# A change to a kernel

A Trainium2 kernel in raw Bass. Each change is traced through the code before it is run; then its result is given, and at the end why.

## The inputs

From the reference program:

~~~python
kernel_name = 'mk_vit_tower_d2_tok_img768_r4_2e4bf3'
~~~

The reference program's inputs, by name, type and shape:

~~~text
x: float32 [16, 3, 96, 96]
L0_tok_ln1_g: float32 [768]
L0_tok_ln1_b: float32 [768]
L0_tok_W_lin: float32 [768, 192]
L0_tok_b_lin: float32 [192]
L0_tok_ln2_g: float32 [192]
L0_tok_ln2_b: float32 [192]
L0_tok_pos_embedding: float32 [1, 37, 192]
L0_tok_cls_token: float32 [1, 1, 192]
L0_attn_W_in: float32 [192, 768]
L0_attn_W_x: float32 [384, 128]
L0_attn_W_dt: float32 [384, 384]
L0_attn_b_dt: float32 [384]
L0_attn_A_log: float32 [64]
L0_attn_D: float32 [384]
L0_attn_W_out: float32 [384, 192]
L0_ffn_gate_weight: float32 [8, 192]
L0_ffn_w1: float32 [8, 192, 768]
L0_ffn_b1: float32 [8, 768]
L0_ffn_w2: float32 [8, 768, 192]
L0_ffn_b2: float32 [8, 192]
L1_attn_w_qkv: float32 [192, 576]
L1_attn_w_out: float32 [192, 192]
L1_attn_b_out: float32 [192]
L1_attn_ln_g: float32 [192]
L1_attn_ln_b: float32 [192]
L1_ffn_Wg: float32 [192, 8]
L1_ffn_W1: float32 [8, 192, 384]
L1_ffn_b1: float32 [8, 384]
L1_ffn_W2: float32 [8, 384, 192]
L1_ffn_b2: float32 [8, 192]
~~~

## The kernel

This version passes the check below. Parts that the changes do not touch are left out, as marked.

~~~python
import math
from contextlib import ExitStack
import concourse.bass as bass
from concourse import mybir
ALU = mybir.AluOpType
ACT = mybir.ActivationFunctionType
F32 = mybir.dt.float32
FR = mybir.dt.float32r
BF16 = mybir.dt.bfloat16
I32 = mybir.dt.int32
AX_X = mybir.AxisListType.X
B, CH, IMG, PATCH = 16, 3, 96, 16
G = IMG // PATCH
N = G * G
T = N + 1
TOK = B * T
D = 192
P = 96
K = D // P
PD = CH * PATCH * PATCH
DI = 2 * D
KI = DI // P
NS = 64
E = 8
NH, HD = 12, 16
# ... lines 26 to 31 left out
HALVES = ((0, TOK // 2), (TOK // 2, TOK))
def halves(x):
    return x.rearrange("p (i f) -> p i f", i=2)
ROW_BLIN, ROW_LN2G, ROW_LN2B, ROW_BDT, ROW_D = 0, 2, 4, 6, 10
ROW_BOUT, ROW_LNG, ROW_LNB, ROW_GW, ROW_CLS, ROW_POS = 14, 16, 18, 20, 36, 38
NROWS = ROW_POS + 2 * T
# ... lines 38 to 48 left out
def layer_norm_pe(pe, s, x, sq, over, width):
# ... lines 50 to 54 left out
    for p in range(2):
        pe.wait_ge(s["squared"], s["base"] + p + 1)
# ... lines 57 to 61 left out
    for p in range(2):
        pe.wait_ge(s["rstd"], s["base"] + p + 1)
# ... lines 64 to 68 left out
def layer_norm_act(act, s, xc, sq, eps, width):
    act.activation(s["first"][:, :], eps[:, :], ACT.Sqrt)
    for p in range(2):
        act.wait_ge(s["centred"], s["base"] + p + 1)
        act.activation(piece(sq, width, p), piece(xc, width, p), ACT.Square).then_inc(s["squared"], 1)
    for p in range(2):
        act.wait_ge(s["var"], s["base"] + p + 1)
        act.activation(s["rstd_q"][:, p, 0:width // 8], s["bank"](2 + p)[:, 0:width // 8], ACT.Sqrt,
                       bias=eps[:, :]).then_inc(s["std"], 1)
def layer_norm_dve(dve, s, x, xc, out, width):
    n, q = width // 2, width // 8
    for p in range(2):
        dve.wait_ge(s["mean"], s["base"] + p + 1)
        mean = s["bank"](p)[0:P, 0:n].rearrange("p (j i) -> p j i", j=4)
        dve.tensor_tensor(piece(xc, width, p), piece(x, width, p), mean.unsqueeze(1).to_broadcast([P, K, 4, q]),
                          ALU.subtract).then_inc(s["centred"], 1)
    for p in range(2):
        dve.wait_ge(s["std"], s["base"] + p + 1)
        dve.reciprocal(s["rstd_q"][:, p, 0:q], s["rstd_q"][:, p, 0:q]).then_inc(s["rstd"], 1)
    for p in range(2):
        dve.wait_ge(s["spread"], s["base"] + p + 1)
        dve.tensor_tensor(piece(out, width, p), piece(xc, width, p),
                          rstd_spread(s, width, p).unsqueeze(1).to_broadcast([P, K, 4, q]),
                          ALU.mult).then_inc(s["out"], 1)
def build_tower(nc, A, out):
    with ExitStack() as whole:
        def sem(name):
            return whole.enter_context(nc.semaphore(name))
        def sb_in(ctx, tag=""):
            return lambda name, shape, dt=F32: ctx.enter_context(nc.sbuf_tensor(tag + name, shape, dt))
        sb = sb_in(whole)
        PS = whole.enter_context(nc.psum_tensor("PS", [128, 8 * BANK], F32))
        def bank(i, n=1):
            return PS[:, i * BANK:(i + n) * BANK]
# ... lines 103 to 109 left out
        V = sb("V", [P, NROWS])
        VB = sb("VB", [128, NROWS_B])
# ... lines 112 to 115 left out
        norm = dict(layer_norm_sems(sem), first=sb("first_sqrt", [128, 1]), rstd_q=sb("rstd_q", [128, 2, TOK // 8]),
# ... lines 117 to 124 left out
        build_moe(nc, A, sem, sb_in, bank, locals(), layer=0)
        build_attention(nc, A, sem, sb_in, bank, locals())
        build_moe(nc, A, sem, sb_in, bank, locals(), layer=1, out=out)
def build_tokens(nc, A, sem, sb_in, bank, g):
    h, ident, over, ones, eps, V, VB = (g[n] for n in ("h", "ident", "over", "ones", "eps", "V", "VB"))
# ... lines 130 to 136 left out
    with ExitStack() as ctx:
        sb = sb_in(ctx)
        img = sb("img", [B * G, CH, PATCH, G, PATCH])
        normed = sb("normed", [B * G, G, CH * PATCH, PATCH])
        rows = sb("rows", [NROWS, P])
# ... lines 142 to 177 left out
        with nc.Block() as block:
# ... lines 179 to 193 left out
            def _(pool):
# ... lines 195 to 203 left out
                pool.affine_select(out=ident[:, :], in_=ident[:, :], compare_op=ALU.not_equal, fill=1.0,
                                   base=0, pattern=[[-1, 128]], channel_multiplier=1).then_inc(s_ident, 1)
# ... lines 206 to 208 left out
            def _(act):
                for name, row, n in (("L0_tok_b_lin", ROW_BLIN, 2), ("L0_tok_ln2_g", ROW_LN2G, 2),
# ... lines 211 to 213 left out
                    act.dma_start(rows[row:row + n, :], A[name].rearrange("(r p) -> r p", p=P)).then_inc(s_rows, 16)
# ... lines 215 to 232 left out
                act.activation(rstd1[:, :], mv[:, :, 1], ACT.Sqrt, bias=eps[0:B * G, :]).then_inc(s_pstd, 1)
# ... lines 234 to 240 left out
                for p, (a, b) in enumerate(pieces):
                    for m in range(K):
                        act.wait_ge(s_lin, 2 * p + m + 1)
                        act.activation(y0[:, m, a:b], bank(4 + 2 * m + p)[0:P, 0:b - a], ACT.Identity,
                                       bias=V[:, ROW_BLIN + m:ROW_BLIN + m + 1]).then_inc(s_y0, 1)
                layer_norm_act(act, L, xc, sq, eps, NP)
                act.wait_ge(L["out"], L["base"] + 2)
                for k in range(K):
                    act.activation(y0[:, k, :], y1[:, k, :], ACT.Identity,
                                   bias=V[:, ROW_LN2B + k:ROW_LN2B + k + 1],
                                   scale=V[:, ROW_LN2G + k:ROW_LN2G + k + 1]).then_inc(s_aff, 1)
            @block.tensor
            def _(pe):
                pe.wait_ge(s_ident, 1)
                pe.wait_ge(s_rows, 15 * 16)
                pe.transpose(bank(7)[0:P, 0:NROWS], rows[:, :], ident[0:NROWS, 0:NROWS]).then_inc(s_vecT, 1)
# ... lines 257 to 290 left out
            def _(dve):
# ... lines 292 to 302 left out
                def normalize(n):
                    dve.tensor_scalar(normed[:, n, :, :], flat[:, :, n, :], mv[:, n, 0:1], rstd1[:, n:n + 1],
                                      ALU.subtract, ALU.mult).then_inc(s_norm, 1)
                def copy_patches(i):
# ... lines 307 to 309 left out
                    dve.tensor_scalar(xT[:, p, j, :], turned(i), col_1[:, c, u:u + 1], col_1[:, c, 2 + u:3 + u],
                                      ALU.mult, ALU.add).then_inc(s_pTd, 1)
# ... lines 312 to 314 left out
                dve.tensor_copy(V[:, :], bank(7)[0:P, 0:NROWS]).then_inc(s_vec, 1)
# ... lines 316 to 326 left out
                dve.tensor_tensor(cp[:, :], V[:, ROW_CLS:ROW_CLS + K], pos[:, :, 0], ALU.add).then_inc(s_cls, 1)
                dve.wait_ge(s_cls, 1)
                for k in range(K):
# ... lines 330 to 332 left out
                    dve.tensor_tensor(hv[:, :, 1:T].rearrange("p b (g n) -> p b g n", n=G),
                                      y0[:, k, :].rearrange("p (n b g) -> p b g n", n=G, b=B),
                                      pos[:, k, 1:T].rearrange("p (g n) -> p g n", n=G).unsqueeze(1).to_broadcast([P, B, G, G]),
                                      ALU.add)
def build_scan_block(nc, A, sem, sb_in, bank, g):
    h, ident, over, ones, eps, V = (g[n] for n in ("h", "ident", "over", "ones", "eps", "V"))
    xn, xc, sq = (g[n] for n in ("xn", "xc", "sq"))
    GRP = P // 4
    COLS = GRP * T
    STEPS = DI // 2 // GRP
    ROWS = 3 * KI
    C4 = STEPS // 2
    HC = COLS // 2
    CG, CT = 4, 10
    TP = CG * CT
    TILES = CT * 33
    HT = TOK // 2
    HB = B // 2
    ALL = B * STEPS
# ... lines 352 to 376 stand in the diff
        def within_states(i, at, *shape):
            n = math.prod(shape)
            flat = hs[0:P, i, :, :, :].rearrange("p f t c -> p (f t c)")[:, at:at + n]
# ... lines 380 to 383 left out
        w_b = within_states(0, KI * DI, KI, 2, NS)
        w_c = within_states(0, KI * (DI + 2 * NS), KI, 2, NS)
        v, e, xp = (within_states(1, i * KI * TOK, KI, TOK) for i in range(3))
        dt = e
        l = silu
        dtx = l
        s_w = sem("scan_weights")
        s_wout = sem("wout_loaded")
        s_sel = sem("sel_set")
# ... lines 393 to 396 left out
        s_xpa = sem("x_copied_act")
# ... lines 398 to 401 left out
        s_dtc = sem("dt_chain")
        s_hi = sem("part_hi")
        s_r1 = sem("part_r1")
        s_mid = sem("part_mid")
        s_lo = sem("part_lo")
        s_bc = sem("bc_copied")
# ... lines 408 to 417 stand in the diff
        s_u = sem("u_ready")
        s_sc = sem("scanned")
        s_y = sem("y_summed")
# ... lines 421 to 425 left out
        s_oa = sem("scan_out_added")
        OUT_FROM = 13
        OUT_BANK = 2 * ((ALL - 3) % 3)
        DONE_EARLY = B - 2
        L = dict(g["norm"], base=LN_SCAN)
# ... lines 431 to 436 stand in the diff
            return 4 * (piece - 1) + link
        def decay_ps(n):
            return bank(2 * (n % 3), 2)[:, BANK - HC:BANK + HC]
        def from_one(eng, s, count):
            if count > 0:
                eng.wait_ge(s, count)
# ... lines 443 to 449 stand in the diff
            @block.sync
            def _(sp):
                sp.dma_start(w_in[:, :, :], A["L0_attn_W_in"].rearrange("(k p) d -> p k d", p=P)).then_inc(s_w, 16)
                sp.dma_start(w_dt, A["L0_attn_W_dt"].rearrange("(k p) d -> p k d", p=P)).then_inc(s_w, 16)
                wx = A["L0_attn_W_x"].rearrange("(k p) d -> p k d", p=P)
                for u in range(2):
                    sp.dma_start(a_neg[u * NS:(u + 1) * NS, :],
                                 A["L0_attn_A_log"].rearrange("(n a) -> n a", a=1)).then_inc(s_w, 16)
                    sp.dma_start(w_b[:, :, u, :], wx[:, :, 0:NS]).then_inc(s_w, 16)
                    sp.dma_start(w_c[:, :, u, :], wx[:, :, NS:2 * NS]).then_inc(s_w, 16)
# ... lines 460 to 510 stand in the diff
                def project_x(p, m):
                    a, b = HALVES[p]
                    for k in range(K):
# ... lines 514 to 516 left out
                def project_dt(p, i):
                    a, b = HALVES[p]
                    m = ORDER[i]
                    for k in range(KI):
                        mm = pe.matmul(half_bank(i, p)[0:P], w_dt[:, k, m * P:(m + 1) * P], xp[:, k, a:b],
                                       start=(k == 0), stop=(k == KI - 1))
                    mm.then_inc(s_pj, 1)
                def project_bc(p, which):
                    a, b = HALVES[p]
                    pe.wait_ge(s_v, 2 * p + which + 1)
                    w = (w_b, w_c)[which]
                    for k in range(KI):
                        mm = pe.matmul(half_bank(2 * p + which, 0), w[:, k, :, :].rearrange("p u n -> p (u n)"), xp[:, k, a:b],
                                       start=(k == 0), stop=(k == KI - 1))
                    mm.then_inc(s_pj, 1)
# ... lines 532 to 539 stand in the diff
                    mm.then_inc(s_pj, 1)
# ... lines 541 to 558 stand in the diff
                        pe.wait_ge(s_sc, STEPS * (b + 1))
                        pe.wait_ge(s_cb, 3 * b + 3)
                        from_one(pe, s_yd, b)
                    for i in range(first, last):
                        for q in range(CG):
                            t = q * CT + i
                            if t < T:
                                at = q * TILES + 32 * i
                                mm = pe.matmul(bank(Y_BANK)[32 * q:32 * q + 32, 0:DI // 2],
                                               c_diag[:, b % 2, at:at + 32], hs[:, b % 2, :, t, :],
# ... lines 569 to 571 left out
                def turn_y(b):
                    pe.wait_ge(s_yc, b + 1)
                    for c in range(2):
# ... lines 575 to 592 stand in the diff
                    a, b = first * T, last * T
                    at = a - TOK // 2
                    for m in range(K):
                        for k in range(KI):
                            mm = pe.matmul(bank(OUT_BANK + m)[0:P, at:at + b - a], w_out[:, k, m * P:(m + 1) * P],
                                           yT[:, k, a:b], start=(k == 0), stop=(k == KI - 1))
                    mm.then_inc(s_po, 1)
                pe.wait_ge(s_w, 8 * 16)
                pe.wait_ge(L["out"], L["base"] + 2)
# ... lines 602 to 607 left out
                pe.wait_ge(s_xpa, KI)
                for i in range(KI):
                    project_dt(1, i)
                for p in range(2):
                    for which in range(2):
# ... lines 613 to 619 stand in the diff
                    if n + 1 < ALL:
                        spread(n + 1)
                    if b >= 1 and 1 <= c < len(ROUNDS):
# ... lines 623 to 631 stand in the diff
                project_last(B // 2, DONE_EARLY)
                sums(B - 1, 0, CT)
                turn_y(B - 1)
                project_last(DONE_EARLY, B)
            @block.scalar
            def _(act):
                layer_norm_act(act, L, xc, sq, eps, TOK)
                act.wait_ge(s_w, 8 * 16)
                act.activation(a_neg[:, :], a_neg[:, :], ACT.Exp).then_inc(s_ae, 1)
                act.wait_ge(s_ae, 1)
                act.mul(a_neg[:, :], a_neg[:, :], -1.0).then_inc(s_ae, 1)
                def copy_x(m):
                    a, b = HALVES[1]
                    act.wait_ge(s_pj, PX + KI + m + 1)
                    act.copy(xp[:, m, a:b], half_bank(m, 1)[0:P]).then_inc(s_xpa, 1)
                def softplus_in(p, i):
                    (a, b), m, piece = HALVES[p], ORDER[i], KI * p + i + 1
# ... lines 649 to 651 left out
                    act.activation(e[:, m, a:b], e[:, m, a:b], ACT.Exp, scale=-1.0).then_inc(s_soft, 1)
# ... lines 653 to 658 left out
                def part_hi(p, i):
                    (a, b), m, piece = HALVES[p], ORDER[i], KI * p + i + 1
                    act.wait_ge(s_dtc, dt_chain(FIRST, piece))
                    act.copy(parts[:, 0, m, a:b], dt[:, m, a:b]).then_inc(s_hi, 1)
                def part_mid(p, i):
                    (a, b), m, piece = HALVES[p], ORDER[i], KI * p + i + 1
                    act.wait_ge(s_r1, piece)
                    act.copy(parts[:, 1, m, a:b], v[:, m, a:b]).then_inc(s_mid, 1)
                def copy_bc(p, which):
                    a, b = HALVES[p]
                    act.wait_ge(s_pj, PBC + 2 * p + which + 1)
                    act.copy((Bs, Cs)[which][:, a:b], half_bank(2 * p + which, 0)).then_inc(s_bc, 1)
                def copy_b(b):
                    act.wait_ge(s_bc, 2 * (b // HB) + 2)
                    from_one(act, s_u, STEPS * (b - 1))
                    act.copy(bb[:, b % 2, :], Bs[:, b * T:(b + 1) * T]).then_inc(s_cb, 1)
                def copy_c(b):
                    from_one(act, s_y, b - 1)
                    for u in range(2):
                        diag = c_diag[u * NS:(u + 1) * NS, b % 2, :].rearrange("p (t x) -> p t x", x=33)
                        act.copy(diag[:, :, u * CT],
                                 Cs[u * NS:(u + 1) * NS, b * T:b * T + TP]).then_inc(s_cb, 1)
                def copy_y(b):
                    act.wait_ge(s_y, b + 1)
                    act.copy(y_tok[:, b % 2, :].rearrange("p (c f) -> p f c", c=STEPS),
                             bank(Y_BANK)[:, 0:DI // 2].rearrange("p (f c) -> p f c", c=STEPS)).then_inc(s_yc, 1)
                def copy_z(job):
                    p, m = divmod(job, KI)
# ... lines 687 to 698 stand in the diff
                    softplus_in(0, i)
                for i in range(KI):
                    softplus_ln(0, i)
                for i in range(KI):
                    softplus_in(1, i)
                    part_hi(0, i)
# ... lines 705 to 721 stand in the diff
                    act.wait_ge(s_pdt, n + 1)
                    d = decay_ps(n).rearrange("p (f t) -> p f t", t=T)[:, :, 1:T]
                    act.activation(d, d, ACT.Exp, scale=a_neg[:, 0:1]).then_inc(s_da, 1)
                    if c == 5 and b >= 1:
                        copy_y(b - 1)
                    if c == 2:
# ... lines 728 to 751 stand in the diff
                            sv = sel[32 * q:32 * q + ROWS, :, half * NS:(half + 1) * NS]
                            pool.affine_select(out=sv, in_=sv, compare_op=ALU.not_equal, fill=1.0,
                                               base=-(part * KI + 2 * half), pattern=[[-1, 2], [0, NS]],
                                               channel_multiplier=1).then_inc(s_sel, 1)
                        n += 2
                        pool.wait_ge(s_sel, n)
                pool.memset(c_diag[:, :, :], 0.0).then_inc(s_cz, 1)
                pool.memset(Cs[:, TOK:], 0.0).then_inc(s_cz, 1)
# ... lines 760 to 781 stand in the diff
                    gate_y(b)
            @block.vector
            def _(dve):
                layer_norm_dve(dve, L, h, xc, xn, TOK)
                def bias_dt(p, i):
                    (a, b), m = HALVES[p], ORDER[i]
                    dve.wait_ge(s_pj, PDT + KI * p + i + 1)
                    dve.tensor_scalar(v[:, m, a:b], half_bank(i, p)[0:P], V[:, ROW_BDT + m:ROW_BDT + m + 1], None,
                                      ALU.add).then_inc(s_v, 1)
                def correct(p, i):
                    (a, b), m, piece = HALVES[p], ORDER[i], KI * p + i + 1
                    dve.wait_ge(s_soft, soft(ONE, piece))
                    dve.scalar_tensor_tensor(e[:, m, a:b], l[:, m, a:b], -1.0, e[:, m, a:b],
                                             ALU.add, ALU.subtract).then_inc(s_cor, 1)
                def finish_dt(p, i):
                    (a, b), m, piece = HALVES[p], ORDER[i], KI * p + i + 1
                    dve.wait_ge(s_ln, piece)
                    dve.tensor_tensor(l[:, m, a:b], l[:, m, a:b], e[:, m, a:b], ALU.subtract).then_inc(s_dtc, 1)
                    dve.wait_ge(s_dtc, dt_chain(SUM, piece))
                    dve.scalar_tensor_tensor(dt[:, m, a:b], v[:, m, a:b], 0.0, l[:, m, a:b],
                                             ALU.max, ALU.add).then_inc(s_dtc, 1)
                    dve.wait_ge(s_dtc, dt_chain(DT, piece))
                    dve.tensor_tensor(dtx[:, m, a:b], dt[:, m, a:b], xp[:, m, a:b], ALU.mult).then_inc(s_dtc, 1)
                    dve.wait_ge(s_dtc, dt_chain(DTX, piece))
                    dve.memset(dt[:, m, a:b].rearrange("p (b t) -> p b t", t=T)[:, :, 0:1], 0.0).then_inc(s_dtc, 1)
                def rest_of_dt(p, i):
                    (a, b), m, piece = HALVES[p], ORDER[i], KI * p + i + 1
                    dve.wait_ge(s_hi, piece)
                    dve.tensor_tensor(v[:, m, a:b], dt[:, m, a:b], parts[:, 0, m, a:b], ALU.subtract).then_inc(s_r1, 1)
                def part_lo(p, i):
                    (a, b), m, piece = HALVES[p], ORDER[i], KI * p + i + 1
                    dve.wait_ge(s_mid, piece)
                    dve.tensor_tensor(parts[:, 2, m, a:b], v[:, m, a:b], parts[:, 1, m, a:b], ALU.subtract).then_inc(s_lo, 1)
                def add_first(m):
                    a, b = HALVES[0]
                    dve.wait_ge(s_po, m + 1)
                    dve.tensor_tensor(h[:, m, a:b], h[:, m, a:b], bank(7)[0:P, 0:b - a], ALU.add).then_inc(s_oa, 1)
# ... lines 819 to 826 left out
                for m in range(KI):
                    dve.wait_ge(s_pj, PX + m + 1)
                    dve.tensor_copy(xp[:, m, a:b], half_bank(m, 0)[0:P]).then_inc(s_xp, 1)
# ... lines 830 to 841 left out
                        part_lo(0, i - 2)
                rest_of_dt(0, KI - 1)
                part_lo(0, KI - 2)
# ... lines 845 to 852 stand in the diff
                        rest_of_dt(1, i - 1)
                    if i >= 2:
                        part_lo(1, i - 2)
# ... lines 856 to 858 left out
                dve.wait_ge(s_pj, PZ)
                dve.wait_ge(s_cz, 3)
                for n in range(ALL):
# ... lines 862 to 875 stand in the diff
                dve.tensor_tensor(h[:, :, a:b], h[:, :, a:b], halves(bank(OUT_BANK, 2))[0:P, :, 0:b - a], ALU.add)
def build_attention(nc, A, sem, sb_in, bank, g):
    h, ident, over, ones, eps, V = (g[n] for n in ("h", "ident", "over", "ones", "eps", "V"))
# ... lines 879 to 881 left out
    STEPS = B // 2
    TQ = 64
    with ExitStack() as ctx:
        sb = sb_in(ctx)
        q = sb("q", [128, NG, B, TQ])
        keys = sb("keys", [128, NG, B, HG, T])
# ... lines 888 to 894 left out
        s_z = sem("att_zeroed")
# ... lines 896 to 921 left out
        with nc.Block() as block:
            @block.gpsimd
            def _(pool):
                pool.memset(keys[:, :, :, :, :], 0.0).then_inc(s_z, 1)
                pool.memset(q[:, :, :, T:TQ], 0.0).then_inc(s_z, 1)
                pool.memset(v[:, :, :, HD:32], 0.0).then_inc(s_z, 1)
                for r in range(STEPS):
                    pn = pr[:, r % 2, :].rearrange("p (n t) -> p n t", n=NH)
                    pool.wait_ge(s_rc, r + 1)
                    pool.tensor_tensor(pn, pn, sm[:, r % 2, :].unsqueeze(2).to_broadcast([128, NH, T]), ALU.mult).then_inc(s_pr, 1)
            @block.tensor
            def _(pe):
# ... lines 934 to 943 left out
                pe.wait_ge(L["out"], L["base"] + 2)
# ... lines 945 to 958 left out
                pe.wait_ge(s_z, 3)
# ... lines 960 to 973 left out
                def heads(r):
# ... lines 975 to 977 left out
                    for n in range(NH):
                        for u in range(2):
                            at = slice(TQ * u, TQ * (u + 1))
# ... lines 981 to 1014 left out
            def _(act):
                layer_norm_act(act, L, xc, sq, eps, TOK)
                for n in range(2 * NG):
# ... lines 1018 to 1021 left out
                    else:
                        if n == NG:
                            act.wait_ge(s_z, 1)
# ... lines 1025 to 1027 left out
                def exp(r):
                    act.wait_ge(s_sub, r + 1)
                    act.activation(pr[:, r % 2, :], pr[:, r % 2, :], ACT.Exp, scale=HD ** -0.5).then_inc(s_exp, 1)
# ... lines 1031 to 1057 left out
                for m in range(K):
                    for p, (a, b) in enumerate(HALVES):
                        act.wait_ge(s_y, 2 * m + p + 1)
                        act.activation(y[:, m, a:b], bank(4 + 2 * m + p)[0:P, 0:b - a], ACT.Identity,
                                       bias=V[:, ROW_BOUT + m:ROW_BOUT + m + 1]).then_inc(s_ye, 1)
                layer_norm_act(act, L2, xc, sq, eps, TOK)
                act.wait_ge(L2["out"], L2["base"] + 2)
                for k in range(K):
                    act.activation(y[:, k, :], y[:, k, :], ACT.Identity, bias=V[:, ROW_LNB + k:ROW_LNB + k + 1],
                                   scale=V[:, ROW_LNG + k:ROW_LNG + k + 1]).then_inc(s_af, 1)
            @block.vector
            def _(dve):
                layer_norm_dve(dve, L, h, xc, xn, TOK)
                def shift(r):
                    s = r % 2
                    sv = bank(s)[:, 0:NH * T].rearrange("p (n t) -> p n t", n=NH)
                    pv = pr[:, s, :].rearrange("p (n t) -> p n t", n=NH)
                    dve.wait_ge(s_s, r + 1)
                    dve.tensor_reduce(mx[:, s, :], sv, AX_X, ALU.max).then_inc(s_mx, 1)
# ... lines 1077 to 1079 left out
                    dve.tensor_tensor(pv, sv, mx[:, s, :].unsqueeze(2).to_broadcast([128, NH, T]), ALU.subtract).then_inc(s_sub, 1)
# ... lines 1081 to 1087 left out
                for c in range(NG):
                    dve.wait_ge(s_z, 1)
# ... lines 1090 to 1112 left out
def build_moe(nc, A, sem, sb_in, bank, g, layer, out=None):
    h, ident, over, ones, eps, V, VB = (g[n] for n in ("h", "ident", "over", "ones", "eps", "V", "VB"))
# ... lines 1115 to 1124 left out
    LAST = TOK - 4 * 128
    NB2 = 3
    with ExitStack() as ctx:
        sb = sb_in(ctx, f"{tag}_")
# ... lines 1129 to 1207 left out
        with nc.Block() as block:
# ... lines 1209 to 1242 left out
            def _(pool):
# ... lines 1244 to 1250 left out
                for c, fill in ((0, 0.0), (1, -1.0)):
                    pool.affine_select(out=valid[:, c:c + 1], in_=valid[:, c:c + 1], compare_op=ALU.is_ge, fill=fill,
                                       base=LAST - 1, pattern=[[0, 1]], channel_multiplier=-1).then_inc(s_pad, 1)
                if layer == 0:
# ... lines 1255 to 1261 left out
                    pool.affine_select(out=tri[:, :], in_=ones[0:E, 0:E], compare_op=ALU.is_ge, fill=0.0,
                                       base=-1, pattern=[[1, E]], channel_multiplier=-1).then_inc(s_pad, 1)
# ... lines 1264 to 1266 left out
                for s in range(2):
                    pool.wait_ge(s_w1[s], 48)
                    pool.wait_ge(s_whi, s + 1)
                    pool.tensor_tensor(w1_p[s][1][:, :], w1[s][:, 0, :], w1_p[s][0][:, 0, :].bitcast(F32),
                                       ALU.subtract).then_inc(s_spa, 1)
                    pool.wait_ge(s_spa, s + 1)
                    up = w1_p[s][0][64:128, 1, :]
                    pool.tensor_tensor(up, w1[s][64:128, 1, :], up.bitcast(F32), ALU.subtract).then_inc(s_sp1, 1)
# ... lines 1275 to 1604 left out
~~~

## The check

Each version is built for the chip and then run in the instruction-level simulator with its race detector on. The run must end, and the outputs must be finite and agree with the reference within bounds. A version can fail by a data race, a semaphore race, a deadlock, NaN or inf, wrong values, a read of memory that it has not written, or a refusal by the build. The simulator fills memory that was never written with NaN and refuses most reads of bytes that still belong to an earlier tile.

## Change 1, to the kernel above

~~~diff
--- before.py
+++ after.py
@@ -352,25 +352,30 @@
     ROUNDS = (0, 3, 6, 8, CT)
     ORDER = (0, 2, 1, 3)
     XR = 64
-    Z_FROM, SILU_AT, GATES_FROM = 6, 10 * STEPS + 2, 11
+    BY_DMA = STEPS - 2
+    XC = BY_DMA * GRP - P
+    NX = 2 * (STEPS - BY_DMA)
+    Z_FROM, GATES_FROM = 2, 6
+    SILU_AT = (6 * STEPS + 2, 10 * STEPS + 2)
     bc_d = nc.dram_tensor("bc_rows", [B, ROWS, P, T], BF16).ap()
     x_d = nc.dram_tensor("x_rows", [B, KI, P, T], F32).ap()
+    xr_d = nc.dram_tensor("x_part_rows", [B, 6, P - XC, T], BF16).ap()
     with ExitStack() as ctx:
         sb = sb_in(ctx)
         sel = sb("sel", [128, 2, 128], BF16)
-        sel_x = sb("sel_x", [XR + KI, 128])
+        sel_x = sb("sel_x", [XR + 6, 128], BF16)
         a_neg = sb("a_neg", [128, 1])
         Bs = sb("Bs", [128, TOK])
         Cs = sb("Cs", [128, TOK + TP - T])
         c_diag = sb("c_diag", [128, 2, CG * TILES])
         parts = sb("parts", [P, 3, KI, TOK], BF16)
+        x_parts = sb("x_parts", [P, 3, 2, TOK], BF16)
         xs = sb("xs", [128, STEPS, COLS])
         silu = sb("silu", [P, KI, TOK])
         yT = sb("yT", [P, KI, TOK + TP - T])
         w_out = sb("w_out", [P, KI, D])
         w_in = sb("w_in", [P, K, 2 * DI])
-        rows = sb("rows_bc", [32 + ROWS, 2, C4, HC], BF16)
-        xr = sb("x_short", [XR + KI, 2, HC])
+        rows = sb("rows_bc", [XR + 6, 2, C4, HC], BF16)
         hs = sb("hs", [128, 2, GRP, T, STEPS])
         y_tok = sb("y_tok", [128, 2, DI // 2])
         bb = sb("bb", [128, 2, T])
@@ -408,10 +413,12 @@
         s_z = sem("z_and_silu")
         s_xw = [sem("x_stored_first"), sem("x_stored_last")]
         s_px = sem("x_spread")
-        s_xc = sem("x_short_copied")
+        s_xc = sem("x_spread_copied")
+        s_xs = sem("x_parts_chain")
         s_wr = [sem("rows_stored_0"), sem("rows_stored_1")]
         s_rd = [sem("rows_loaded_0"), sem("rows_loaded_1")]
-        s_x = [sem(f"x_loaded_{j}") for j in range(STEPS // 2)]
+        s_rx = [sem("x_rows_loaded_0"), sem("x_rows_loaded_1")]
+        s_x = [sem(f"x_loaded_{j}") for j in range(BY_DMA // 2)]
         s_cb = sem("b_and_c_copied")
         s_pdt = sem("dt_spread")
         s_da = sem("decay_ready")
@@ -431,6 +438,7 @@
         PX, PDT, PBC, PZ = 0, 2 * KI, 4 * KI, 4 * KI + 4
         ABS, EXP, ONE = range(1, 4)
         SUM, DT, DTX, FIRST = range(1, 5)
+        HI, R1, MID, LO = range(1, 5)
         def soft(link, piece):
             return 3 * (piece - 1) + link
         def dt_chain(link, piece):
@@ -443,7 +451,13 @@
         Y_BANK, JOB_BANK = 6, 7
         def z_job(n):
             b, c = divmod(n, STEPS)
-            return 2 * (b - Z_FROM) + c // 6 if Z_FROM <= b < Z_FROM + KI and c in (4, 6) else None
+            return b - Z_FROM if Z_FROM <= b < Z_FROM + 2 * KI and c == 6 else None
+        def x_jobs(n):
+            b, c = divmod(n, STEPS)
+            return [i for i in range(NX) if c == ((2, 3, 4, 4), (0, 1, 2, 3))[b > 0][i]]
+        def z_copied(b):
+            jobs = max(0, min(b - Z_FROM, 2 * KI))
+            return jobs + (jobs > KI)
         def half_bank(i, p):
             return bank(KI * p + i)[:, 0:HT]
         with nc.Block() as block:
@@ -460,51 +474,71 @@
                 sp.dma_start(w_out[:, :, :], A["L0_attn_W_out"].rearrange("(k p) d -> p k d", p=P)).then_inc(s_wout, 16)
                 def store_x(p, i):
                     m = ORDER[i]
+                    n = XC if m % 2 else P
                     sp.wait_ge(s_dtc, dt_chain(DTX, KI * p + i + 1))
-                    sp.dma_start(x_d[HB * p:HB * (p + 1), m, :, :].rearrange("b p t -> p b t"),
-                                 dtx[:, m, HT * p:HT * (p + 1)].rearrange("p (b t) -> p b t", t=T)).then_inc(s_xw[i // 2], 16)
+                    sp.dma_start(x_d[HB * p:HB * (p + 1), m, 0:n, :].rearrange("b p t -> p b t"),
+                                 dtx[0:n, m, HT * p:HT * (p + 1)].rearrange("p (b t) -> p b t", t=T)).then_inc(s_xw[i // 2], 16)
                 def store_rows(b):
                     sp.wait_ge(s_lo, KI * (b // HB + 1))
                     sp.dma_start(bc_d[b].rearrange("r p t -> p r t"),
                                  parts[:, :, :, b * T:(b + 1) * T].rearrange("p i k t -> p (i k) t")
                                  ).then_inc(s_wr[b % 2], 16)
+                def store_x_rows(b):
+                    sp.wait_ge(s_xs, LO * (b // HB + 1))
+                    sp.dma_start(xr_d[b].rearrange("r p t -> p r t"),
+                                 x_parts[XC:P, :, :, b * T:(b + 1) * T].rearrange("p i u t -> p (i u) t")
+                                 ).then_inc(s_wr[b % 2], 16)
                 def load_rows(b):
-                    sp.wait_ge(s_wr[b % 2], 16 * (b // 2 + 1))
                     from_one(sp, s_pdt, STEPS * (b - 1))
                     src = bc_d[b].rearrange("r (c g f) t -> g r c (f t)", c=C4, g=2)
                     for g in range(2):
                         sp.dma_start(rows[32 * g:32 * g + ROWS, b % 2, :, :], src[g]).then_inc(s_rd[b % 2], 16)
-                    for i in range(2):
-                        sp.wait_ge(s_xw[i], 32 * (b // HB + 1))
-                    from_one(sp, s_px, b - 1)
-                    sp.dma_start(xr[XR:XR + KI, b % 2, :],
-                                 x_d[b, :, P - GRP // 2:P, :].rearrange("m p t -> m (p t)")).then_inc(s_rd[b % 2], 16)
+                def load_x_rows(b):
+                    from_one(sp, s_px, NX * (b - 1))
+                    sp.dma_start(rows[XR:XR + 6, b % 2, :, :],
+                                 xr_d[b].rearrange("r (c f) t -> r c (f t)", c=C4)).then_inc(s_rx[b % 2], 16)
                 def load_x(b, j):
-                    if b == 0:
-                        sp.wait_ge(s_xw[j // 2], 32)
                     at = 2 * j * COLS
-                    n = 2 * COLS - (HC if j == STEPS // 2 - 1 else 0)
                     for u in range(2):
-                        src = x_d[b, 2 * u:2 * u + 2].rearrange("m p t -> (m p t)")[at:at + n]
-                        sp.dma_start(xs[u * NS:(u + 1) * NS, 2 * j:2 * j + 2, :].rearrange("p s f -> p (s f)")[:, 0:n],
+                        src = x_d[b, 2 * u:2 * u + 2].rearrange("m p t -> (m p t)")[at:at + 2 * COLS]
+                        sp.dma_start(xs[u * NS:(u + 1) * NS, 2 * j:2 * j + 2, :].rearrange("p s f -> p (s f)"),
                                      src.partition_broadcast(NS)).then_inc(s_x[j], 16)
-                for i in range(KI):
+                for i in range(KI - 1):
                     store_x(0, i)
+                sp.wait_ge(s_xw[0], 32)
+                load_x(0, 0)
+                store_x(0, KI - 1)
                 store_rows(0)
-                load_x(0, 0)
+                load_x(0, 1)
+                sp.wait_ge(s_wr[0], 16)
                 load_rows(0)
-                for j in range(1, STEPS // 2):
-                    load_x(0, j)
+                sp.wait_ge(s_xw[1], 32)
+                load_x(0, 2)
+                store_x_rows(0)
                 store_rows(1)
+                store_x_rows(1)
+                sp.wait_ge(s_wr[0], 32)
+                load_x_rows(0)
+                sp.wait_ge(s_wr[1], 32)
+                load_rows(1)
+                load_x_rows(1)
+                store_rows(2)
+                store_x_rows(2)
                 for b in range(1, B):
-                    load_rows(b)
+                    for j in range(BY_DMA // 2):
+                        sp.wait_ge(s_sc, STEPS * (b - 1) + 2 * j + 2)
+                        if b == HB:
+                            sp.wait_ge(s_xw[j // 2], 64)
+                        load_x(b, j)
+                        if j == 0 and b <= KI:
+                            store_x(1, b - 1)
+                        if j == 1 and b + 2 < B:
+                            store_rows(b + 2)
+                            store_x_rows(b + 2)
                     if b + 1 < B:
-                        store_rows(b + 1)
-                    for j in range(STEPS // 2):
-                        sp.wait_ge(s_sc, STEPS * (b - 1) + 2 * j + 2)
-                        load_x(b, j)
-                    if 2 <= b < 2 + KI:
-                        store_x(1, b - 2)
+                        sp.wait_ge(s_wr[(b + 1) % 2], 32 * ((b + 1) // 2 + 1))
+                        load_rows(b + 1)
+                        load_x_rows(b + 1)
             @block.tensor
             def _(pe):
                 layer_norm_pe(pe, L, h, sq, over[:, :], TOK)
@@ -532,8 +566,8 @@
                 def project_z(job):
                     p, m = divmod(job, KI)
                     a, b = HALVES[p]
-                    from_one(pe, s_z, job)
-                    pe.wait_ge(s_xc, Z_FROM + job // 2 + 1)
+                    from_one(pe, s_z, job + (job >= KI))
+                    pe.wait_ge(s_xc, NX * (Z_FROM + job + 1))
                     for k in range(K):
                         mm = pe.matmul(bank(JOB_BANK)[0:P, 0:HT], w_in[:, k, DI + m * P:DI + (m + 1) * P], xn[:, k, a:b],
                                        start=(k == 0), stop=(k == K - 1))
@@ -541,18 +575,20 @@
                 def spread(n):
                     b, c = divmod(n, STEPS)
                     if c == 0:
-                        pe.wait_ge(s_rd[b % 2], 48 * (b // 2 + 1))
+                        pe.wait_ge(s_rd[b % 2], 32 * (b // 2 + 1))
                     from_one(pe, s_sc, n - 2)
                     for g in range(2):
                         r = slice(32 * g, 32 * g + ROWS)
                         mm = pe.matmul(decay_ps(n)[:, g * HC:(g + 1) * HC], sel[r, c // C4, :],
                                        rows[r, b % 2, c % C4, :], start=True, stop=True)
                     mm.then_inc(s_pdt, 1)
-                def spread_x(b):
-                    from_one(pe, s_xc, b)
-                    from_one(pe, s_oa, min(b - OUT_FROM, K))
-                    from_one(pe, s_z, min(2 * (b - Z_FROM), 2 * KI))
-                    pe.matmul(bank(JOB_BANK)[:, 0:HC], sel_x[XR:XR + KI, :], xr[XR:XR + KI, b % 2, :],
+                def spread_x(b, i):
+                    if i == 0:
+                        pe.wait_ge(s_rx[b % 2], 16 * (b // 2 + 1))
+                        from_one(pe, s_oa, min(b - OUT_FROM, K))
+                        from_one(pe, s_z, z_copied(b))
+                    from_one(pe, s_xc, NX * b + i)
+                    pe.matmul(bank(JOB_BANK)[:, 0:HC], sel_x[XR:XR + 6, :], rows[XR:XR + 6, b % 2, i, :],
                               start=True, stop=True).then_inc(s_px, 1)
                 def sums(b, first, last):
                     if first == 0:
@@ -575,18 +611,16 @@
                         mm = pe.transpose(bank(Y_BANK)[0:P, 256 + c * 128:256 + (c + 1) * 128],
                                           y_tok[:, b % 2, c * P:(c + 1) * P], ident[:, :])
                     mm.then_inc(s_yt, 1)
-                def project_first(n):
-                    b, c = divmod(n - 5, STEPS)
+                def project_first(b, first):
                     m = b - OUT_FROM
-                    if not (0 <= m < K and c < KI):
-                        return
-                    if c == 0:
+                    if first == 0:
                         pe.wait_ge(s_wout, 16)
                         pe.wait_ge(s_gy, B // 2)
-                        pe.wait_ge(s_xc, b + 1)
-                    mm = pe.matmul(bank(7)[0:P, 0:TOK // 2], w_out[:, c, m * P:(m + 1) * P], yT[:, c, 0:TOK // 2],
-                                   start=(c == 0), stop=(c == KI - 1))
-                    if c == KI - 1:
+                        pe.wait_ge(s_xc, NX * (b + 1))
+                    for k in range(first, first + KI // 2):
+                        mm = pe.matmul(bank(JOB_BANK)[0:P, 0:TOK // 2], w_out[:, k, m * P:(m + 1) * P], yT[:, k, 0:TOK // 2],
+                                       start=(k == 0), stop=(k == KI - 1))
+                    if first:
                         mm.then_inc(s_po, 1)
                 def project_last(first, last):
                     pe.wait_ge(s_gy, last)
@@ -613,7 +647,7 @@
                         project_bc(p, which)
                 pe.wait_ge(s_bc, 4)
                 pe.wait_ge(s_v, 2 * KI)
-                pe.wait_ge(s_sel, 16)
+                pe.wait_ge(s_sel, 20)
                 spread(0)
                 for n in range(ALL):
                     b, c = divmod(n, STEPS)
@@ -623,9 +657,10 @@
                         sums(b - 1, ROUNDS[c - 1], ROUNDS[c])
                     if b >= 1 and c == 5:
                         turn_y(b - 1)
-                    project_first(n)
-                    if c == 2:
-                        spread_x(b)
+                    for i in x_jobs(n):
+                        spread_x(b, i)
+                    if OUT_FROM <= b < OUT_FROM + K and c in (5, 6):
+                        project_first(b, (c - 5) * (KI // 2))
                     if z_job(n) is not None:
                         project_z(z_job(n))
                 pe.wait_ge(s_sc, ALL - 2)
@@ -687,12 +722,20 @@
                     a, b = HALVES[p]
                     act.wait_ge(s_pj, PZ + job + 1)
                     for i in range(2):
-                        act.wait_ge(s_xw[i], 64)
+                        act.wait_ge(s_xw[i], 32 * (p + 1))
+                    act.wait_ge(s_xs, LO * (p + 1))
                     act.copy(silu[:, m, a:b], bank(JOB_BANK)[0:P, 0:HT]).then_inc(s_z, 1)
-                def copy_short(b):
-                    act.wait_ge(s_px, b + 1)
-                    from_one(act, s_sc, STEPS * b)
-                    act.copy(xs[:, STEPS - 1, HC:COLS], bank(JOB_BANK)[:, 0:HC]).then_inc(s_xc, 1)
+                def copy_spread(b, i):
+                    act.wait_ge(s_px, NX * b + i + 1)
+                    from_one(act, s_sc, STEPS * (b - 1) + BY_DMA + i // 2 + 1)
+                    act.copy(xs[:, BY_DMA + i // 2, i % 2 * HC:(i % 2 + 1) * HC], bank(JOB_BANK)[:, 0:HC]).then_inc(s_xc, 1)
+                def x_part(p, which):
+                    a, b = HALVES[p]
+                    act.wait_ge(s_xs, LO * p + which - 1) if which == MID else act.wait_ge(s_dtc, dt_chain(FIRST, KI * (p + 1)))
+                    src = v if which == MID else dtx
+                    act.copy(x_parts[:, which // 2, :, a:b], src[:, 1::2, a:b]).then_inc(s_xs, 1)
+                def skip_y(m):
+                    act.mul(yT[:, m, 0:TOK], xp[:, m, :], V[0:P, ROW_D + m:ROW_D + m + 1]).then_inc(s_xpa, 1)
                 for m in range(KI):
                     copy_x(m)
                 for i in range(KI):
@@ -705,17 +748,22 @@
                     if i:
                         part_mid(0, i - 1)
                 part_mid(0, KI - 1)
+                x_part(0, HI)
                 for i in range(KI):
                     softplus_ln(1, i)
-                for p in range(2):
-                    for which in range(2):
-                        copy_bc(p, which)
+                act.activation(y_tok[0:P, 0, 0:1], a_neg[0:P, :], ACT.Exp)
+                copy_bc(0, 0)
+                copy_b(0)
+                x_part(0, MID)
+                copy_bc(0, 1)
+                for which in range(2):
+                    copy_bc(1, which)
                 for i in range(KI):
                     part_hi(1, i)
                     if i:
                         part_mid(1, i - 1)
                 part_mid(1, KI - 1)
-                copy_b(0)
+                x_part(1, HI)
                 act.wait_ge(s_cz, 3)
                 for n in range(ALL):
                     b, c = divmod(n, STEPS)
@@ -728,24 +776,34 @@
                         copy_c(b)
                         if b + 1 < B:
                             copy_b(b + 1)
-                    if c == 3:
-                        copy_short(b)
+                    for i in x_jobs(n - 1):
+                        copy_spread(b, i)
+                    if n == 1:
+                        x_part(1, MID)
+                    if n < 2 * KI and n % 2:
+                        skip_y(n // 2)
                     if z_job(n - 1) is not None:
                         copy_z(z_job(n - 1))
-                    if n == SILU_AT:
-                        act.wait_ge(s_z, 2 * KI)
-                        act.activation(silu[:, :, :], silu[:, :, :], ACT.Silu).then_inc(s_z, 1)
+                    if n in SILU_AT:
+                        p = SILU_AT.index(n)
+                        half = silu[:, :, HALVES[p][0]:HALVES[p][1]]
+                        act.wait_ge(s_z, (KI + 1) * p + KI)
+                        act.activation(half, half, ACT.Silu).then_inc(s_z, 1)
                 copy_y(B - 1)
             @block.gpsimd
             def _(pool):
                 pool.memset(sel[:, :, :], 0.0).then_inc(s_sel, 1)
                 pool.memset(sel_x[:, :], 0.0).then_inc(s_sel, 1)
-                pool.wait_ge(s_sel, 2)
-                for half in range(2):
-                    sv = sel_x[XR:XR + KI, half * NS:(half + 1) * NS]
-                    pool.affine_select(out=sv, in_=sv, compare_op=ALU.not_equal, fill=1.0,
-                                       base=-(2 * half + 1), pattern=[[0, NS]], channel_multiplier=1).then_inc(s_sel, 1)
-                n = 4
+                n = 2
+                pool.wait_ge(s_sel, n)
+                for part in range(3):
+                    for half in range(2):
+                        sv = sel_x[XR:XR + 6, half * NS:(half + 1) * NS]
+                        pool.affine_select(out=sv, in_=sv, compare_op=ALU.not_equal, fill=1.0,
+                                           base=-(2 * part + half), pattern=[[0, NS]],
+                                           channel_multiplier=1).then_inc(s_sel, 1)
+                    n += 2
+                    pool.wait_ge(s_sel, n)
                 for part in range(3):
                     for half in range(2):
                         for q in range(2):
@@ -760,22 +818,38 @@
                 pool.memset(yT[:, :, TOK:], 0.0).then_inc(s_cz, 1)
                 def gate_y(b):
                     pool.wait_ge(s_yd, b + 1)
-                    pool.wait_ge(s_z, 2 * KI + 1)
+                    pool.wait_ge(s_z, (KI + 1) * (b // HB + 1))
                     o = yT[:, :, b * T:(b + 1) * T]
                     pool.tensor_tensor(o, o, silu[:, :, b * T:(b + 1) * T], ALU.mult).then_inc(s_gy, 1)
+                def x_rest(p, which):
+                    a, b = HALVES[p]
+                    pool.wait_ge(s_xs, LO * p + which - 1)
+                    if which == R1:
+                        pool.wait_ge(s_lo, KI * (p + 1))
+                        pool.tensor_tensor(v[:, 1::2, a:b], dtx[:, 1::2, a:b], x_parts[:, 0, :, a:b],
+                                           ALU.subtract).then_inc(s_xs, 1)
+                    else:
+                        pool.tensor_tensor(x_parts[:, 2, :, a:b], v[:, 1::2, a:b], x_parts[:, 1, :, a:b],
+                                           ALU.subtract).then_inc(s_xs, 1)
+                x_rest(0, R1)
+                x_rest(0, LO)
                 gated = 0
                 for n in range(ALL):
                     b, c = divmod(n, STEPS)
                     if c == 0:
                         pool.wait_ge(s_cb, 3 * b + 1)
-                    if c % 2 == 0:
+                    if c % 2 == 0 and c < BY_DMA:
                         pool.wait_ge(s_x[c // 2], 32 * (b + 1))
-                    if c == STEPS - 1:
-                        pool.wait_ge(s_xc, b + 1)
+                    if c >= BY_DMA:
+                        pool.wait_ge(s_xc, NX * b + 2 * (c - BY_DMA) + 2)
                     x = xs[:, c, :].rearrange("p (f t) -> p f t", t=T)
                     pool.tensor_tensor(x, x, bb[:, b % 2, :].unsqueeze(1).to_broadcast([128, GRP, T]),
                                        ALU.mult).then_inc(s_u, 1)
-                    if b >= GATES_FROM and c % 3 == 0 and gated <= b - 2:
+                    if n == 1:
+                        x_rest(1, R1)
+                    if n == 3:
+                        x_rest(1, LO)
+                    if b >= GATES_FROM and c in (1, 5) and gated <= min(b - 2, HB - 1 if b < SILU_AT[1] // STEPS + 1 else B):
                         gate_y(gated)
                         gated += 1
                 for b in range(gated, B):
@@ -845,8 +919,6 @@
                 correct(1, KI - 1)
                 part_lo(0, KI - 1)
                 dve.wait_ge(s_xpa, KI)
-                for m in range(KI):
-                    dve.tensor_scalar(yT[:, m, 0:TOK], xp[:, m, :], V[:, ROW_D + m:ROW_D + m + 1], None, ALU.mult)
                 for i in range(KI):
                     finish_dt(1, i)
                     if i:
@@ -862,14 +934,17 @@
                     b, c = divmod(n, STEPS)
                     if c == 0:
                         from_one(dve, s_y, b - 1)
+                    if n == STEPS:
+                        dve.wait_ge(s_xpa, 2 * KI)
+                        dve.wait_ge(s_xs, 2 * LO)
                     dve.wait_ge(s_da, n + 1)
                     dve.wait_ge(s_u, n + 1)
                     dve.tensor_tensor_scan(hs[:, b % 2, :, :, c].rearrange("p f t -> p (f t)"),
                                            decay_ps(n), xs[:, c, :], 0.0, ALU.mult, ALU.add).then_inc(s_sc, 1)
                     if c == 6 and b >= 1:
                         take_y(b - 1)
-                    if c == 1 and 0 <= b - OUT_FROM - 1 < K:
-                        add_first(b - OUT_FROM - 1)
+                    if c == 7 and 0 <= b - OUT_FROM < K:
+                        add_first(b - OUT_FROM)
                 take_y(B - 1)
                 dve.wait_ge(s_po, K + 2)
                 a, b = HALVES[1]
~~~

### Trace

1. The diff, hunk by hunk.
 - Constants: `BY_DMA = 6`, GRP = 24, STEPS = 8, so `XC = 144 - 96 = 48`, `NX = 4`; `GATES_FROM` 6, `SILU_AT` = (50, 82). DRAM `xr_d` is new.
 - Buffers: `sel_x` becomes bf16 of 70 rows; `x_parts` is new; `rows` grows to 70 partitions; `xr` is dropped.
 - Semaphores: `s_xs`, `s_rx` new; `s_x` shrinks to 3.
 - sync: split stores, `load_rows(b + 1)` now issued at the end of iteration b.
 - PE: four `spread_x` matmuls per sample; `project_first` in two parts.
 - ACT: `copy_spread`, `x_part`, `skip_y`, two-half SiLU. Pool: selector, `x_rest`, gates. DVE: `yT` skip removed, new waits at n = 8, `add_first` at c = 7.

2. Space. `x_parts` is 3*2*592*2 = 7104 bytes per partition. `sel_x` falls from 512 to 256 bytes; `xr` frees 2*HC*4 = 2*444*4 = 3552 bytes. `rows` keeps its free size. Net growth is about 3.2 KiB; the total cannot be formed because allocations are omitted.

3. Geometry. Step c covers channels 24c to 24c+23 in each half u; a half is m = 2u, 2u+1. Steps 0 to 5 cover 144 channels: all of the even chunk and 48 of the odd one. `store_x` writes n = 48 for odd m, and `load_x` reads at most (4+2)*COLS = 144*37 elements from `x_d[b, 2u:2u+2]`, where chunk 2u+1 starts at 96*37. Every byte read was written. Partitions 48 to 95 of odd chunks go through `x_parts[XC:P]`; `1::2` selects m = 1, 3, so u = 0, 1. Row r = 2*part + u, matching `base=-(2 * part + half)`. `xr_d[b]` row has 48*37 elements, split c = 4, f = 12: 444 = HC. Piece i goes to step 6+i//2, half i%2. Correct.

4. DMA partition start 48: does it break an engine rule? It is a DMA only. Engines use partitions 64 to 69 for the matmul operands, a 6-row contraction at start 64, with bf16 on both sides. Legal by tile position. Pool `affine_select` at partition 64 is also as before.

5. Selector count. Two memsets give 2; the x loop adds 6, n = 8; the rows loop adds 3*2*2 = 12, total 20, matching PE's `wait_ge(s_sel, 20)`. Before: 2+2+12 = 16. Consistent. In the x loop each part waits for n, and regions within a part are disjoint columns.

6. `s_xs` chain: HI by ACT (1), R1 by Pool (2), MID by ACT (3), LO by Pool (4), then 5 to 8. ACT's `x_part(1, HI)` waits on `s_dtc` only, not on `s_xs` 4. Could it bring the fifth increment early? It follows ACT's `x_part(0, MID)`, which waits 2, but not Pool's `x_rest(0, LO)`. Values: after MID (3), HI of p = 1 could increment to 4 before Pool's LO lands. Then sync's `wait_ge(s_xs, LO)` for `store_x_rows(0)` could be met by the ACT increment rather than LO.
 What separates them? Between MID and `x_part(1, HI)` ACT runs `copy_bc` and `part_hi(1, i)`, `part_mid(1, i-1)`. `part_mid(1, i)` waits `s_r1` piece 5 and up, from DVE `rest_of_dt(1, i)`. `part_hi` waits DVE `finish_dt`. For `part_hi` and `part_mid`, a DVE dependence on Pool's LO would be the only link.

7. Does DVE wait for Pool's LO? `v[:, 1::2, a:b]` for p = 0 is Pool scratch; DVE's p = 1 pieces use columns 592/2 on, disjoint. DVE printed waits in that region: `s_xpa`, `s_dtc`, `s_ln`, `s_hi`, `s_mid`. None is `s_xs`. `dve.wait_ge(s_xs, 2 * LO)` is at n = 8, later. `dve.wait_ge(s_cz, 3)` comes from Pool before `x_rest(0, ...)` in the printed order (memsets, then `gate_y` definition, then `x_rest(0, R1)`). So it does not cover LO.
 ACT's `act.wait_ge(s_cz, 3)` follows `x_part(1, HI)` and in any case covers only the memsets. Hence increment five (ACT, HI of p = 1) is not ordered after increment four (Pool, LO of p = 0).

8. Does any other increment gate hold HI back? `x_part(1, HI)` waits `s_dtc >= dt_chain(FIRST, 8)` = 32, all of DVE's own. DVE's path to 32 goes through `finish_dt(1, i)`: `s_ln` from ACT `softplus_ln(1, i)`, queued before MID. `part_lo(1, i-2)` waits `s_mid`. PE has `project_bc`, waiting `s_v`, no `s_xs`. The Pool engine feeds none of these before its scan-loop products. Pool's R1 is ordered by ACT's MID wait, but LO is not.
 On sync, `store_x_rows(0)` waits `s_xs >= 4`. The fourth increment can be Pool's LO or ACT's HI. If HI comes first, the store reads `x_parts[:, 2]` while Pool writes it. In ordinary timing LO needs one Pool pass over 2*296 elements, while ACT performs three `copy_bc` and eight part copies; the data would normally be right, but no semaphore orders it.

9. Does Pool's second wait have the same exposure? `x_rest(1, R1)` waits 5 and Pool itself made LO earlier, so 5 means HI done; fine. ACT's `x_part(1, MID)` at n = 1 waits `LO + 2` = 6, which needs Pool's R1 for p = 1; fine. `copy_z` waits 4(p+1), later than everything through `s_xc`. The lone exposed wait is sync's 4 for samples 0 to 2.

10. Remaining places. `yT` writes move to ACT `skip_y`, counted on `s_xpa` 5 to 8; DVE's `wait_ge(s_xpa, KI)` counts ACT alone, in order; n = 8 waits 8 before the first `take_y`. The `xp` alias is in `hs[:, 1]`; the scan of b = 1 first writes it at n = 8, after that wait. `v` there too, closed by `s_xs` 8.
 `rows` refill: `load_rows(b+1)` waits `s_pdt` 8b, `load_x_rows` `s_px` 4b. Slots match.
 `s_wr[0]`: sample 0 adds 16 for rows and 16 for x rows. Sync waits 16 before `store_x_rows(0)` is issued, so the count is unambiguous; then 32. `store_rows(2)` adds only after 32 was waited. Steady state waits 32*((b+1)//2+1): b = 1 waits 64 on `s_wr[0]`, and `store_rows(3)` goes to the other semaphore. Sound.
 `s_xw[0]`: 32 is waited on sync before `store_x(1, 0)`; at b = 8, 64.
 `JOB_BANK`: `project_z(job)` after `s_xc` 4(b+1); `spread_x(b, 0)` waits `z_copied`: for b = 7, 5 jobs plus 1 SiLU is 6, while job 4 needs SiLU at n = 50, before it on ACT. Good. b = 13 `project_first` waits 56; `add_first` at c = 7 then `s_oa`.
 Gating: b < 11 limits `gated` to 7; closed. Deadlock: x pieces for b = 0 at c = 2 to 4 are copied one step later, before steps 6 and 7; ACT's MID at n = 1 needs Pool after its n = 1 product, which needs nothing from ACT beyond `copy_b(0)`. No cycle.

11. Weighing: values and progress look sound on the likely schedule. The one defect followed through is `s_xs`: `store_x_rows(0)`'s wait on 4 can be met by ACT's HI of the second half instead of Pool's LO. A detector that checks ordering of increments against waits would report it on every schedule. The same missing edge also permits a data race on `x_parts`, but the semaphore itself is the earlier thing met. The forecast is a semaphore race.

Verdict before the run: it fails with a semaphore race (chance of passing: 24 in 100).

### Result

The version deadlocked.

~~~text
DeadlockException: Deadlock detected!
simulate(): machine quiescent with 30 timeline(s) still parked — deadlock:
  core 0 I-2230: parked on SemWait { wait: SyncWait { sync_type: semaphore, id: 148, ant_name: Some("bc_copied"), wait_mode: sem_ge_imm, wait_value: Some(2), wait_reg: None }, receive_overhead_ns: 8 }
  core 0 I-2949: parked on SemWait { wait: SyncWait { sync_type: semaphore, id: 154, ant_name: Some("x_parts_chain"), wait_mode: sem_ge_imm, wait_value: Some(3), wait_reg: None }, receive_overhead_ns: 35 }
[cut]
~~~

## Trying a fix

The message, cut after two waits, says that `bc_copied` (`s_bc`) never reaches 2 and `x_parts_chain` (`s_xs`) never reaches 3. Change 1 put `copy_b(0)` directly after `copy_bc(0, 0)`. It waits for 2*(0//HB)+2 = 2, but only one copy has incremented `s_bc`; the second, `copy_bc(0, 1)`, stands behind it in the same scalar queue. `x_part(0, MID)`, third in the chain, is queued there too, so Pool parks in `x_rest(0, LO)` at 3. A repair must put both first-half copies before `copy_b(0)`; moving that call leaves the counts alone. Separately, steps 6 to 8 found that `x_part(1, HI)` can give increment 4 before Pool's LO. It needs a wait for 4, or the deadlock's cure would uncover that race.

~~~diff
--- before.py
+++ after.py
@@ -732,5 +732,7 @@
                 def x_part(p, which):
                     a, b = HALVES[p]
-                    act.wait_ge(s_xs, LO * p + which - 1) if which == MID else act.wait_ge(s_dtc, dt_chain(FIRST, KI * (p + 1)))
+                    from_one(act, s_xs, LO * p + which - 1)
+                    if which == HI:
+                        act.wait_ge(s_dtc, dt_chain(FIRST, KI * (p + 1)))
                     src = v if which == MID else dtx
                     act.copy(x_parts[:, which // 2, :, a:b], src[:, 1::2, a:b]).then_inc(s_xs, 1)
@@ -754,7 +756,7 @@
                 act.activation(y_tok[0:P, 0, 0:1], a_neg[0:P, :], ACT.Exp)
                 copy_bc(0, 0)
+                copy_bc(0, 1)
                 copy_b(0)
                 x_part(0, MID)
-                copy_bc(0, 1)
                 for which in range(2):
                     copy_bc(1, which)
~~~

With both first-half copies ahead of it, `copy_b(0)` finds `s_bc` at 2, and MID then frees Pool. The new wait makes the second HI the fifth increment; Pool's LO needs only the earlier MID, so no cycle arises. The other counts on `s_wr`, `s_xw`, `s_z` and `s_xc` hold when recounted. What remains is a fault hidden behind the deadlock, perhaps in left-out lines or the early read of `a_neg`. A pass is more likely than not. Chance of passing: 70 in 100.

The patched version passed the check.

The run confirms that the deadlock is gone; the patched version was not run on a chip. The patch cures it, giving up MID's place ahead of `copy_bc(0, 1)`. "A repair must put both first-half copies before `copy_b(0)`" is too strong: `copy_b` reads only `Bs`, so a wait for `2 * (b // HB) + 1` would be another place to mend. The added `s_xs` wait was not tested alone, so its need is not proven by a run.

## Why change 1 failed

The deciding rule is one of order: an engine takes its stream in order, so a wait cannot be met by an increment that stands behind it in the same stream. In the earlier version `copy_b(0)` followed all four `copy_bc` calls, and that order protected its wait.

A chip would hang too (not run): the Trainium skill's PSUM page says the ScalarE queue is strict FIFO, so nothing overtakes the wait.

The trace in hindsight. Step 10 went wrong. It closed progress with "which needs nothing from ACT beyond `copy_b(0)`" and "No cycle", taking for granted that `copy_b(0)` itself could run. The quoted clause is also false in itself: Pool runs `x_rest(0, R1)` and `x_rest(0, LO)` before its first product, and these wait for ACT's HI and MID. No step put the new ACT order beside the wait inside `copy_b(0)`. Step 6 mentioned `copy_bc` only as work after MID and did not count it. Step 11's "values and progress look sound" falls with it as to progress.

The ordering gap of steps 6 to 8 is real in the printed lines: `x_part(1, HI)` had no wait on `s_xs`, so its increment could stand in for LO's in sync's wait for 4. The run stopped before `x_part(1, HI)`, so no report of it was seen, and "on every schedule" in step 11 is untested. The patched version does not have the gap: `from_one(act, s_xs, LO * p + which - 1)` waits for 4 there, which orders the fifth increment after the four that sync's wait counts.

To carry over. When a change moves a call earlier in one engine's stream, evaluate the waits inside it and count the increments issued before it. If the missing increment is issued only later by that same engine, the stream blocks itself.
